# A change to a kernel

A Trainium2 kernel in raw Bass. Each change is traced through the code before it is run; then its result is given, and at the end why.

## The inputs

The reference program's inputs, by name, type and shape:

~~~text
x: float32 [4, 512, 128]
ctx_1024: float32 [4, 32, 128]
mask_1_bf0: bool [1]
L0_attn_Wq: float32 [128, 1024]
L0_attn_Wk: float32 [128, 1024]
L0_attn_Wv: float32 [128, 1024]
L0_attn_Wg: float32 [128, 1024]
L0_attn_Wa: float32 [128, 16]
L0_attn_ba: float32 [16]
L0_attn_Wo: float32 [1024, 128]
L0_attn_gn_w: float32 [1024]
L0_attn_gn_b: float32 [1024]
L0_xattn_W1: float32 [128, 128]
L0_xattn_b1: float32 [128]
L0_xattn_W2: float32 [128, 128]
L0_xattn_b2: float32 [128]
L0_xattn_W3: float32 [128, 128]
L0_ffn_Wqkv: float32 [6, 128, 3072]
L0_ffn_q_scale: float32 [6, 64]
L0_ffn_k_scale: float32 [6, 64]
L0_ffn_Wo: float32 [6, 1024, 128]
L0_ffn_ln_g: float32 [6, 128]
L0_ffn_ln_b: float32 [6, 128]
L0_ffn_W1: float32 [6, 128, 682]
L0_ffn_b1: float32 [6, 682]
L0_ffn_W2: float32 [6, 341, 128]
L0_ffn_b2: float32 [6, 128]
~~~

## The kernel

This version passes the check below. Parts that the changes do not touch are left out, as marked.

~~~python
import numpy as np
import concourse.bass as bass
from concourse import mybir
F32 = mybir.dt.float32
ALU = mybir.AluOpType
ACT = mybir.ActivationFunctionType
AX = mybir.AxisListType.X
PARTS = 128
def due(value):
    return not isinstance(value, int) or value > 0
def carver(arena):
    at = [0]
    def carve(*shape):
        n = int(np.prod(shape))
        a = at[0]
        at[0] += n
        v = arena[:, a:a + n]
        if len(shape) == 2:
            v = v.rearrange('p (a b) -> p a b', b=shape[1])
        if len(shape) == 3:
            v = v.rearrange('p (a b c) -> p a b c', b=shape[1], c=shape[2])
        return v
    return carve
def decoder(nc, io, LAYERS=6):
    BATCHES = 4
    SEQ = 512
    BLOCKS = 4
    FFN_PASSES = LAYERS * BATCHES
    ALL_BLOCKS = FFN_PASSES * BLOCKS
    def sb(name, shape):
        return nc.alloc_sbuf_tensor(name, shape, F32)
# ... lines 32 to 43 left out
    ident = sb('ident', [PARTS, PARTS])
    mean_w = sb('mean_w', [PARTS, PARTS])
    window_mask = sb('mask', [PARTS, 2, 64])
# ... lines 47 to 50 left out
    cos_part = cv(2, 1024)
    sin_part = cv(2, 1024)
    qk_norm = cv(2, 1024)
# ... lines 54 to 56 left out
    inv_norms = sb('RS', [PARTS, 2, 16])
    q_t = cv(8, 128)
    k_t = sb('KT', [PARTS, 8, 32 + 256])
    v_win = cv(2, 4, 512)
    heads = cv(1024)
    scores_sb = cv(8, 2, 64)
# ... lines 63 to 92 left out
    Z = av(64)
# ... lines 94 to 114 left out
    ctx_v = av(4, 128)
    ctx_v_batch = av(128)
    cross_p = av(4, 32)
    cross_stat = av(4)
    cross_p_t = pair_decay.rearrange('p a b -> p (a b)')[:, 0:SEQ]
    ident_bf16 = nc.alloc_sbuf_tensor('ident_bf16', [PARTS, 128], BF16)
    causal_bf16_mask = nc.alloc_sbuf_tensor('mkb', [PARTS, 128], BF16)
    psum = nc.alloc_psum_tensor('ps', [PARTS, 8, 512], F32)
    q_psum = psum[:, 0:2, :]
    k_psum = psum[:, 2:4, :]
    psum_a = psum[:, 4:6, :]
    psum_b = psum[:, 6:8, :]
    flat = lambda ap: ap.rearrange('p a b -> p (a b)')
    x_loaded = nc.alloc_semaphore('x_loaded')
    wq_loaded = nc.alloc_semaphore('wq_loaded')
    wk_loaded = nc.alloc_semaphore('wk_loaded')
    wv_loaded = nc.alloc_semaphore('wv_loaded')
    wo_loaded = nc.alloc_semaphore('wo_loaded')
    w1_loaded = nc.alloc_semaphore('w1_loaded')
    w2_loaded = nc.alloc_semaphore('w2_loaded')
    constants_loaded = nc.alloc_semaphore('constants_loaded')
    zeroed = nc.alloc_semaphore('zeroed')
    block_shifted = nc.alloc_semaphore('block_shifted')
    q_projected = nc.alloc_semaphore('q_projected')
    k_projected = nc.alloc_semaphore('k_projected')
    q_squared = nc.alloc_semaphore('q_squared')
    k_squared = nc.alloc_semaphore('k_squared')
    q_sums = nc.alloc_semaphore('q_sums')
    k_sums = nc.alloc_semaphore('k_sums')
    sums_clamped = nc.alloc_semaphore('sums_clamped')
    norms_log = nc.alloc_semaphore('norms_log')
    inverse_norms = nc.alloc_semaphore('inverse_norms')
    tables_scaled = nc.alloc_semaphore('tables_scaled')
    q_cos = nc.alloc_semaphore('q_cos')
    q_sin = nc.alloc_semaphore('q_sin')
    k_cos = nc.alloc_semaphore('k_cos')
    k_sin = nc.alloc_semaphore('k_sin')
    q_rotated = nc.alloc_semaphore('q_rotated')
    k_rotated = nc.alloc_semaphore('k_rotated')
    q_normed = nc.alloc_semaphore('q_normed')
    k_normed = nc.alloc_semaphore('k_normed')
    q_turned = nc.alloc_semaphore('q_turned')
    k_turned = nc.alloc_semaphore('k_turned')
    q_turned_copied = nc.alloc_semaphore('q_turned_copied')
    k_turned_copied = nc.alloc_semaphore('k_turned_copied')
    values_01 = nc.alloc_semaphore('values_01')
    values_23 = nc.alloc_semaphore('values_23')
    values_01_copied = nc.alloc_semaphore('values_01_copied')
    values_23_copied = nc.alloc_semaphore('values_23_copied')
    scores_ready = nc.alloc_semaphore('scores_ready')
    scores_masked = nc.alloc_semaphore('scores_masked')
    scores_max = nc.alloc_semaphore('scores_max')
    scores_shifted = nc.alloc_semaphore('scores_shifted')
    probs_exp = nc.alloc_semaphore('probs_exp')
    probs_sum = nc.alloc_semaphore('probs_sum')
    probs_inverse = nc.alloc_semaphore('probs_inverse')
    probs_ready = nc.alloc_semaphore('probs_ready')
    probs_turned = nc.alloc_semaphore('probs_turned')
    probs_turned_copied = nc.alloc_semaphore('probs_turned_copied')
    heads_turned = nc.alloc_semaphore('heads_turned')
    heads_weighed = nc.alloc_semaphore('heads_weighed')
    heads_copied = nc.alloc_semaphore('heads_copied')
    x_updated = nc.alloc_semaphore('x_updated')
    attn_weights_loaded = nc.alloc_semaphore('attn_weights_loaded')
    attn_small_loaded = nc.alloc_semaphore('attn_small_loaded')
    causal_bf16 = nc.alloc_semaphore('causal_bf16')
    batch_copied = nc.alloc_semaphore('batch_copied')
    attn_projected = nc.alloc_semaphore('attn_projected')
    attn_activated = nc.alloc_semaphore('attn_activated')
    alpha_projected = nc.alloc_semaphore('alpha_projected')
    alpha_abs = nc.alloc_semaphore('alpha_abs')
    alpha_exp = nc.alloc_semaphore('alpha_exp')
    alpha_log = nc.alloc_semaphore('alpha_log')
    alpha_positive = nc.alloc_semaphore('alpha_positive')
    alpha_softplus = nc.alloc_semaphore('alpha_softplus')
    log_alpha_ready = nc.alloc_semaphore('log_alpha_ready')
    tail_sums = nc.alloc_semaphore('tail_sums')
    tail_decays = nc.alloc_semaphore('tail_decays')
    chunk_values = nc.alloc_semaphore('chunk_values')
    chunk_values_copied = nc.alloc_semaphore('chunk_values_copied')
    segment_operand = nc.alloc_semaphore('segment_operand')
    segment_sums = nc.alloc_semaphore('segment_sums')
    segment_decays = nc.alloc_semaphore('segment_decays')
    chunk_keys = nc.alloc_semaphore('chunk_keys')
    chunk_keys_decayed = nc.alloc_semaphore('chunk_keys_decayed')
    head_sums = nc.alloc_semaphore('head_sums')
    head_decays = nc.alloc_semaphore('head_decays')
    queries_decayed = nc.alloc_semaphore('queries_decayed')
    chunk_scores = nc.alloc_semaphore('chunk_scores')
    chunk_scores_decayed = nc.alloc_semaphore('chunk_scores_decayed')
    chunk_out = nc.alloc_semaphore('chunk_out')
    chunk_out_copied = nc.alloc_semaphore('chunk_out_copied')
    state_update = nc.alloc_semaphore('state_update')
    state_ready = nc.alloc_semaphore('state_ready')
    state_decayed = nc.alloc_semaphore('state_decayed')
    state_zeroed = nc.alloc_semaphore('state_zeroed')
    norm_stats = nc.alloc_semaphore('norm_stats')
    norm_aggregated = nc.alloc_semaphore('norm_aggregated')
    group_means = nc.alloc_semaphore('group_means')
    mean_offsets = nc.alloc_semaphore('mean_offsets')
    mean_offsets_squared = nc.alloc_semaphore('mean_offsets_squared')
    group_spread = nc.alloc_semaphore('group_spread')
    group_variances = nc.alloc_semaphore('group_variances')
    group_log = nc.alloc_semaphore('group_log')
    group_inverse = nc.alloc_semaphore('group_inverse')
    group_scale = nc.alloc_semaphore('group_scale')
    group_shift = nc.alloc_semaphore('group_shift')
    group_bias = nc.alloc_semaphore('group_bias')
    heads_normed = nc.alloc_semaphore('heads_normed')
    heads_gated = nc.alloc_semaphore('heads_gated')
    attn_out = nc.alloc_semaphore('attn_out')
    ln_input = nc.alloc_semaphore('ln_input')
    ln_mean = nc.alloc_semaphore('ln_mean')
    ln_centred = nc.alloc_semaphore('ln_centred')
    ln_squared = nc.alloc_semaphore('ln_squared')
    ln_variance = nc.alloc_semaphore('ln_variance')
    ln_log = nc.alloc_semaphore('ln_log')
    ln_inverse = nc.alloc_semaphore('ln_inverse')
    ln_done = nc.alloc_semaphore('ln_done')
    ctx_keys = nc.alloc_semaphore('ctx_keys')
    ctx_keys_copied = nc.alloc_semaphore('ctx_keys_copied')
    ctx_folded = nc.alloc_semaphore('ctx_folded')
    ctx_copied = nc.alloc_semaphore('ctx_copied')
    ctx_bias = nc.alloc_semaphore('ctx_bias')
    ctx_values = nc.alloc_semaphore('ctx_values')
    ctx_values_batch = nc.alloc_semaphore('ctx_values_batch')
    cross_logits = nc.alloc_semaphore('cross_logits')
    cross_max = nc.alloc_semaphore('cross_max')
    cross_shifted = nc.alloc_semaphore('cross_shifted')
    cross_exp = nc.alloc_semaphore('cross_exp')
    cross_sum = nc.alloc_semaphore('cross_sum')
    cross_inverse = nc.alloc_semaphore('cross_inverse')
    cross_probs = nc.alloc_semaphore('cross_probs')
    cross_turned = nc.alloc_semaphore('cross_turned')
    cross_turned_copied = nc.alloc_semaphore('cross_turned_copied')
    cross_out = nc.alloc_semaphore('cross_out')
    heads_turned_copied = nc.alloc_semaphore('heads_turned_copied')
    attn_projected_out = nc.alloc_semaphore('attn_projected_out')
    x_plus_attn = nc.alloc_semaphore('x_plus_attn')
    ffn_shifted = nc.alloc_semaphore('ffn_shifted')
    ffn_mean = nc.alloc_semaphore('ffn_mean')
    ffn_centred = nc.alloc_semaphore('ffn_centred')
    ffn_squared = nc.alloc_semaphore('ffn_squared')
    ffn_variance = nc.alloc_semaphore('ffn_variance')
    ffn_log = nc.alloc_semaphore('ffn_log')
    ffn_inverse = nc.alloc_semaphore('ffn_inverse')
    ffn_normed = nc.alloc_semaphore('ffn_normed')
    ffn_input = nc.alloc_semaphore('ffn_input')
    hidden_ready = nc.alloc_semaphore('hidden_ready')
    gate_gelu = nc.alloc_semaphore('gate_gelu')
    hidden_gated = nc.alloc_semaphore('hidden_gated')
    ffn_out = nc.alloc_semaphore('ffn_out')
    out_stored = nc.alloc_semaphore('out_stored')
    HIDDEN_CHUNKS = [128, 128, 85]
    with nc.Block() as block:
        @block.sync
        def _(sp):
            sp.dma_start(x_all[:, :], io['x']).then_inc(x_loaded, 16)
            for w, k in ((w_q, 'a_wq'), (w_k, 'a_wk'), (w_v, 'a_wv'), (w_gate, 'a_wg')):
                sp.dma_start(w[:, :], io[k]).then_inc(attn_weights_loaded, 16)
# ... lines 275 to 287 left out
            def ffn_w(l):
                sp.dma_start(w_o[:, :, :], io['wo'][l].rearrange('(c p) n -> p c n', p=PARTS)).then_inc(wo_loaded, 16)
            def w1(l):
                sp.dma_start(w_1[:, :], io['w1'][l]).then_inc(w1_loaded, 16)
            def w2(l):
                sp.dma_start(w_2[:, 0:2, :], io['w2'][l, 0:256, :].rearrange('(c p) n -> p c n', p=PARTS)).then_inc(w2_loaded, 16)
                sp.dma_start(w_2[0:85, 2, :], io['w2'][l, 256:341, :]).then_inc(w2_loaded, 16)
# ... lines 295 to 318 left out
        def _(pe):
            mm = nc.tensor.matmul
            def ln(k):
                pe.wait_ge(ln_input, k + 1)
                mm(psum[:, 0, :], mean_w[:, :], normed[:, :], start=True, stop=True).then_inc(ln_mean, 1)
                pe.wait_ge(ln_squared, k + 1)
                mm(psum[:, 1, :], mean_w[:, :], spread[:, :], start=True, stop=True).then_inc(ln_variance, 1)
# ... lines 326 to 415 left out
            def cross_setup():
                pe.wait_ge(attn_small_loaded, 16 * 9)
                mm(psum[:, 0, 0:128], w_cross[:, 0, :], ctx_t, start=True, stop=True).then_inc(ctx_keys, 1)
                pe.wait_ge(ctx_keys_copied, 1)
                mm(psum[:, 1, 0:128], w_cross[:, 1, :], ctx_k, start=True, stop=True).then_inc(ctx_folded, 1)
                mm(psum[0:1, 2, 0:128], b_cross[:, 0:1], ctx_k, start=True, stop=True).then_inc(ctx_bias, 1)
                for b in range(4):
                    m = mm(psum[0:32, 3, b * 128:b * 128 + 128], ctx_t[:, b * 32:b * 32 + 32], w_cross[:, 2, :], start=True, stop=True)
                m.then_inc(ctx_values, 1)
                pe.wait_ge(ctx_copied, 3)
            def step(g, n, it, a, b, c):
                par0 = (n - 1) % 2
                nb = (n - 1) % 4
                ffn = it is not None
                def project(R, w, half):
                    return mm(R[:, half, :], x_shift[:, 32 + n * 128:32 + n * 128 + 128], w[:, half * 512:half * 512 + 512], start=True, stop=True)
                def scores(pairs):
                    for c8 in pairs:
                        for q in range(2):
                            for w in range(4):
                                kc = 32 + 128 * par0 + 32 * (w - 1)
                                m = mm(psum_a[32 * w:32 * w + 32, q, c8 * 64:c8 * 64 + 64], q_t[64 * q:64 * q + 64, c8, 32 * w:32 * w + 32], k_t[64 * q:64 * q + 64, c8, kc:kc + 64], start=True, stop=True)
                    return m
                def values(half):
                    for w in range(2):
                        if half == 0 and w == 1 and c:
                            if b:
                                if due(g):
                                    pe.wait_ge(scores_masked, g)
                            if due(g - 1):
                                pe.wait_ge(values_23_copied, g - 1)
                        col = nb * 128 + (2 * half + w) * 32
                        for par in range(2):
                            m = mm(psum_b[64 * par:64 * par + 64, w, :].rearrange('p (c d) -> p c d', d=64), x_shift[:, col:col + 64], w_v[:, :].rearrange('p (c q d) -> p q c d', q=2, d=64)[:, par], start=True, stop=True)
                    m.then_inc(values_01 if half == 0 else values_23, 1)
                def weigh(pairs):
                    for c8 in pairs:
                        for q in range(2):
                            for w in range(4):
                                m = mm(psum_a[32 * w:32 * w + 32, q, c8 * 64:c8 * 64 + 64], probs_t[64 * q:64 * q + 64, c8, 32 * w:32 * w + 32], v_win[64 * q:64 * q + 64, n % 2, w, c8 * 64:c8 * 64 + 64], start=True, stop=True)
                    return m
                def hid(k):
                    R = (q_psum, k_psum, q_psum)[k]
                    M = HIDDEN_CHUNKS[k]
                    mm(R[0:M, 0, :], w_1[:, k * 128:k * 128 + M], ffn_in[:, :], start=True, stop=True)
                    mm(R[0:M, 1, :], w_1[:, 341 + k * 128:341 + k * 128 + M], ffn_in[:, :], start=True, stop=True).then_inc(hidden_ready, 1)
                if b:
                    if due(g):
                        pe.wait_ge(q_normed, g)
                    if c:
                        if due(g - 2):
                            pe.wait_ge(heads_copied, g - 2)
                    for t in range(8):
                        m = nc.tensor.transpose(flat(psum_a)[:, t * 128:t * 128 + 128], qk_norm[:, 0, t * 128:t * 128 + 128], ident[:, :])
                    m.then_inc(q_turned, 1)
                    if due(g):
                        pe.wait_ge(k_normed, g)
                    if due(g - 2):
                        pe.wait_ge(heads_turned_copied, g - 2)
                    if isinstance(g, int) and g < 3:
# ... lines 476 to 525 left out
                if b:
                    if not a:
                        if due(g):
                            pe.wait_ge(q_turned_copied, g)
                        if due(g):
                            pe.wait_ge(k_turned_copied, g)
                    scores(range(0, 4))
                if a:
                    project(k_psum, w_k, 1).then_inc(k_projected, 1)
                if b:
                    scores(range(4, 8)).then_inc(scores_ready, 1)
                if ffn and n == 2:
                    if due(16 * (it // 4 + 1)):
# ... lines 539 to 607 left out
            pe.wait_ge(causal_bf16, 2)
            cross_setup()
            ab(0)
            with pe.Fori(1, BATCHES) as b:
                ab(b)
            pe.wait_ge(ln_done, 8)
            for g in range(4):
                step(g, g, None, True, g >= 1, g >= 2)
            for n in range(4):
                step(4 + n, n, 0, True, True, True)
            if FFN_PASSES > 2:
                with pe.Fori(1, FFN_PASSES - 1) as it:
                    for n in range(4):
# ... lines 621 to 627 left out
        def _(act):
            A = nc.scalar.activation
            LNEXP = 'natural_log_exp_and_others'
            nc.scalar.preload_act_table_set(LNEXP)
            def ln(k):
                act.wait_ge(ln_centred, k + 1)
                A(spread[:, :], centred[:, :], ACT.Square).then_inc(ln_squared, 1)
                act.wait_ge(ln_variance, k + 1)
                A(spread[:, :], psum[:, 1, :], ACT.Ln, bias=tiny[:, 0:1]).then_inc(ln_log, 1)
                act.wait_ge(ln_log, k + 1)
                A(spread[:, :], spread[:, :], ACT.Exp, scale=-0.5).then_inc(ln_inverse, 1)
            def ab(b):
                if due(8 * b):
                    act.wait_ge(heads_gated, 8 * b)
                for t in range(24):
                    act.wait_ge(attn_projected, 24 * b + t + 1)
                    if t == 0:
                        if due(4 * b):
                            act.wait_ge(chunk_scores, 4 * b)
                    if t == 8:
                        if due(4 * b):
                            act.wait_ge(chunk_keys, 4 * b)
                    A((q_act, k_act, gate_act)[t // 8][:, t % 8, :], psum[:, t % 4, :], ACT.Silu if t < 16 else ACT.Sigmoid).then_inc(attn_activated, 1)
                nc.scalar.preload_act_table_set(LNEXP)
                act.wait_ge(alpha_projected, b + 1)
                A(alpha_tmp, psum[:, 4, 0:64], ACT.Abs).then_inc(alpha_abs, 1)
                act.wait_ge(alpha_abs, b + 1)
                A(alpha_tmp, alpha_tmp, ACT.Exp, scale=-1.0).then_inc(alpha_exp, 1)
                act.wait_ge(alpha_exp, b + 1)
                A(alpha_tmp, alpha_tmp, ACT.Ln, bias=1.0).then_inc(alpha_log, 1)
                act.wait_ge(tail_sums, b + 1)
                A(tail_decay.rearrange('p a b -> p (a b)'), psum[:, 5, 0:64], ACT.Exp).then_inc(tail_decays, 1)
                for n in range(4):
                    k = 4 * b + n
                    act.wait_ge(chunk_values, k + 1)
                    if due(k):
                        act.wait_ge(state_update, k)
                    A(v_chunk, flat(psum[:, 4:6, :]), ACT.Copy).then_inc(chunk_values_copied, 1)
                    act.wait_ge(segment_sums, k + 1)
                    if due(k):
                        act.wait_ge(chunk_scores_decayed, k)
                    for j in range(2):
                        m = A(pair_decay[:, 8 * j:8 * j + 8, :], psum[:, 2 * j:2 * j + 2, :].rearrange('p a (b c) -> p (a b) c', c=128), ACT.Exp)
                    m.then_inc(segment_decays, 1)
                    act.wait_ge(head_sums, k + 1)
                    if due(k):
                        act.wait_ge(state_ready, k)
                    A(head_decay, psum[:, 4:6, :].rearrange('p a (b c) -> p (a b) c', c=128), ACT.Exp).then_inc(head_decays, 1)
                    act.wait_ge(chunk_out, k + 1)
                    if n == 0:
                        if due(b):
                            act.wait_ge(attn_out, b)
                    A(attn_heads[:, :, n * 128:n * 128 + 128], psum[:, 6:8, :].rearrange('p a (b c) -> p (a b) c', c=128), ACT.Copy).then_inc(chunk_out_copied, 1)
                act.wait_ge(group_variances, b + 1)
                A(group_vars[:, 1, :], psum[:, 1, 0:8], ACT.Ln, bias=tiny[:, 0:1]).then_inc(group_log, 1)
                act.wait_ge(group_log, b + 1)
                A(group_vars[:, 1, :], group_vars[:, 1, :], ACT.Exp, scale=-0.5).then_inc(group_inverse, 1)
                ln(2 * b)
                act.wait_ge(cross_shifted, b + 1)
                A(cross_p, cross_p, ACT.Exp, scale=1 / 32).then_inc(cross_exp, 1)
                ln(2 * b + 1)
            def step(g, n, it, a, b, c):
                ffn = it is not None
                if b:
                    if due(g):
                        act.wait_ge(q_turned, g)
                    if due(g - 1):
                        act.wait_ge(scores_ready, g - 1)
                    A(q_t[:, :, :], flat(psum_a).rearrange('p (c t) -> p c t', t=128), ACT.Copy).then_inc(q_turned_copied, 1)
                    if due(g):
                        act.wait_ge(k_turned, g)
                    par = (n - 1) % 2
                    src = flat(psum_b).rearrange('p (c t) -> p c t', t=128)
                    if par == 1:
                        A(k_t[:, :, 0:32], src[:, :, 96:128], ACT.Copy)
                    A(k_t[:, :, 32 + 128 * par:160 + 128 * par], src, ACT.Copy).then_inc(k_turned_copied, 1)
                if ffn and n == 3:
                    act.wait_ge(ffn_normed, it + 1)
                    A(ffn_in[:, :], normed[:, :], ACT.Identity, scale=layer_vecs[:, bass.ds(it // 4 * 9 + 6, 1)], bias=layer_vecs[:, bass.ds(it // 4 * 9 + 7, 1)]).then_inc(ffn_input, 1)
                if a:
                    act.wait_ge(q_projected, g + 1)
                    if due(g):
                        act.wait_ge(q_sums, g)
                    A(squares[:, 0, :], flat(q_psum), ACT.Square).then_inc(q_squared, 1)
                if c:
                    if due(g - 1):
                        act.wait_ge(probs_turned, g - 1)
                    if due(g - 2):
                        act.wait_ge(heads_weighed, g - 2)
                    A(probs_t[:, :, :], flat(psum_b).rearrange('p (c t) -> p c t', t=128), ACT.Copy).then_inc(probs_turned_copied, 1)
                if a:
                    act.wait_ge(k_projected, g + 1)
                    if due(g):
                        act.wait_ge(k_sums, g)
                    A(squares[:, 1, :], flat(k_psum), ACT.Square).then_inc(k_squared, 1)
                if b:
                    pv = (n - 1) % 2
# ... lines 725 to 729 left out
                if a:
                    act.wait_ge(sums_clamped, g + 1)
                    A(norm_logs[:, :], sq_clamped[:, :], ACT.Ln).then_inc(norms_log, 1)
                    act.wait_ge(norms_log, g + 1)
                    if due(g):
                        act.wait_ge(k_normed, g)
                    A(inv_norms[:, :, :].rearrange('p a b -> p (a b)'), norm_logs[:, :], ACT.Exp, scale=-0.5).then_inc(inverse_norms, 1)
                def gelu(k):
                    M = HIDDEN_CHUNKS[k]
                    R = (q_psum, k_psum, q_psum)[k]
                    act.wait_ge(hidden_ready, 3 * it + k + 1)
                    if k == 0:
                        if due(3 * it):
                            act.wait_ge(hidden_gated, 3 * it)
                    A(gate[0:M, k, :], R[0:M, 1, :], ACT.Gelu, bias=layer_vecs[0:M, bass.ds(it // 4 * 9 + 3 + k, 1)]).then_inc(gate_gelu, 1)
# ... lines 745 to 761 left out
                if b:
                    if due(g):
                        act.wait_ge(scores_shifted, g)
                    if due(g - 1):
                        act.wait_ge(probs_turned, g - 1)
                    A(probs[:, :, :, :], scores_sb[:, :, :, :], ACT.Exp).then_inc(probs_exp, 1)
                if ffn and n == 2:
                    act.wait_ge(ffn_centred, it + 1)
                    A(spread[:, :], centred[:, :], ACT.Square).then_inc(ffn_squared, 1)
                if c:
                    if due(g - 1):
                        act.wait_ge(heads_weighed, g - 1)
                    if due(g - 2):
                        act.wait_ge(heads_turned, g - 2)
                    A(heads.rearrange('p (c q d) -> p q c d', q=2, d=64), psum_a.rearrange('p q (c d) -> p q c d', d=64), ACT.Copy).then_inc(heads_copied, 1)
                    if due(g - 1):
                        act.wait_ge(heads_turned, g - 1)
                    nn = (n - 2) % 4
                    if nn == 0:
                        if due((g - 2) // 4):
                            act.wait_ge(attn_projected_out, (g - 2) // 4)
                    A(heads_t[:, :, nn * 128:nn * 128 + 128], flat(psum_b).rearrange('p (c t) -> p c t', t=128), ACT.Copy).then_inc(heads_turned_copied, 1)
                if ffn and n == 2:
                    act.wait_ge(ffn_variance, it + 1)
# ... lines 786 to 806 left out
        def _(dve):
            V = nc.vector
            h16 = lambda ap: ap.rearrange('p (h d) -> p h d', d=64)
            def step(g, n, it, a, b, c):
                ffn = it is not None
                if ffn and n == 3:
                    dve.wait_ge(ffn_inverse, it + 1)
                    V.tensor_tensor(normed[:, :], centred[:, :], spread[:, :], ALU.mult).then_inc(ffn_normed, 1)
                if a and n == 0:
                    ly = g // 16
                    for j in range(4):
                        t = V.tensor_tensor(rotary_tab[:, j, :, :], rotary_base[:, j, :, :], qk_scales[:, j, bass.ds(ly, 1), :].broadcast_to([PARTS, 4, 64]), ALU.mult)
                    t.then_inc(tables_scaled, 1)
                if a:
                    dve.wait_ge(tables_scaled, g // 4 + 1)
                    dve.wait_ge(q_squared, g + 1)
                    if due(g):
                        dve.wait_ge(q_normed, g)
                    src = h16(flat(q_psum))
                    V.tensor_tensor(h16(cos_part[:, 0, :]), src, rotary_tab[:, 2 * 0, n, :].unsqueeze(1).broadcast_to([PARTS, 16, 64]), ALU.mult).then_inc(q_cos, 1)
                    if due(g):
                        dve.wait_ge(q_rotated, g)
                    V.tensor_tensor(h16(sin_part[:, 0, :])[:, :, 0:32], src[:, :, 32:64], rotary_tab[:, 2 * 0 + 1, n, 0:32].unsqueeze(1).broadcast_to([PARTS, 16, 32]), ALU.mult)
                    V.tensor_tensor(h16(sin_part[:, 0, :])[:, :, 32:64], src[:, :, 0:32], rotary_tab[:, 2 * 0 + 1, n, 32:64].unsqueeze(1).broadcast_to([PARTS, 16, 32]), ALU.mult).then_inc(q_sin, 1)
                    if due(g):
                        dve.wait_ge(sums_clamped, g)
                    V.tensor_reduce(sq_sums[:, 0, :], h16(squares[:, 0, :]), AX, ALU.add).then_inc(q_sums, 1)
                    dve.wait_ge(k_squared, g + 1)
                    if due(g):
                        dve.wait_ge(k_normed, g)
                    src = h16(flat(k_psum))
                    V.tensor_tensor(h16(cos_part[:, 1, :]), src, rotary_tab[:, 2 * 1, n, :].unsqueeze(1).broadcast_to([PARTS, 16, 64]), ALU.mult).then_inc(k_cos, 1)
                    if due(g):
                        dve.wait_ge(k_rotated, g)
                    V.tensor_tensor(h16(sin_part[:, 1, :])[:, :, 0:32], src[:, :, 32:64], rotary_tab[:, 2 * 1 + 1, n, 0:32].unsqueeze(1).broadcast_to([PARTS, 16, 32]), ALU.mult)
                    V.tensor_tensor(h16(sin_part[:, 1, :])[:, :, 32:64], src[:, :, 0:32], rotary_tab[:, 2 * 1 + 1, n, 32:64].unsqueeze(1).broadcast_to([PARTS, 16, 32]), ALU.mult).then_inc(k_sin, 1)
                    if b:
                        if due(g):
                            dve.wait_ge(scores_ready, g)
                        if due(g - 1):
                            dve.wait_ge(probs_exp, g - 1)
                        mk = window_mask[:, 0 if (n - 1) % 4 == 0 else 1, :].unsqueeze(1).unsqueeze(1).broadcast_to([PARTS, 2, 8, 64])
                        V.tensor_tensor(scores_sb[:, :, :, :].rearrange('p c q k -> p q c k'), psum_a.rearrange('p q (c k) -> p q c k', k=64), mk, ALU.add).then_inc(scores_masked, 1)
                    V.tensor_reduce(sq_sums[:, 1, :], h16(squares[:, 1, :]), AX, ALU.add).then_inc(k_sums, 1)
                    dve.wait_ge(q_sums, g + 1)
                    dve.wait_ge(k_sums, g + 1)
                    if due(g):
                        dve.wait_ge(norms_log, g)
                    V.tensor_scalar(sq_clamped[:, :], sq_sums[:, :, :].rearrange('p a b -> p (a b)'), 1e-24, None, ALU.max).then_inc(sums_clamped, 1)
                if b and (not a):
                    if due(g):
                        dve.wait_ge(scores_ready, g)
                    if due(g - 1):
                        dve.wait_ge(probs_exp, g - 1)
                    mk = window_mask[:, 0 if (n - 1) % 4 == 0 else 1, :].unsqueeze(1).unsqueeze(1).broadcast_to([PARTS, 2, 8, 64])
                    V.tensor_tensor(scores_sb[:, :, :, :].rearrange('p c q k -> p q c k'), psum_a.rearrange('p q (c k) -> p q c k', k=64), mk, ALU.add).then_inc(scores_masked, 1)
                if ffn and n == 2:
                    dve.wait_ge(attn_projected_out, it + 1)
                    xc = x_all[:, bass.ds(it % 4 * 512, 512)]
                    V.tensor_tensor(xc, q_psum[:, 0, :], xc, ALU.add).then_inc(x_plus_attn, 1)
                if b:
                    if due(g):
                        dve.wait_ge(scores_masked, g)
                    V.tensor_reduce(row_max[:, :].rearrange('p (c q) -> p c q', q=2), scores_sb[:, :, :, :], AX, ALU.max).then_inc(scores_max, 1)
                    if due(g):
                        dve.wait_ge(scores_max, g)
                    s3 = scores_sb[:, :, :, :].rearrange('p c q k -> p (c q) k')
                    V.tensor_tensor(s3, s3, row_max[:, :].unsqueeze(2).broadcast_to([PARTS, 16, 64]), ALU.subtract).then_inc(scores_shifted, 1)
                def hh(k):
                    M = HIDDEN_CHUNKS[k]
                    R = (q_psum, k_psum, q_psum)[k]
                    dve.wait_ge(gate_gelu, 3 * it + k + 1)
                    if k == 0:
                        if due(it):
                            dve.wait_ge(ffn_out, it)
                    V.scalar_tensor_tensor(out=hidden[0:M, k, :], in0=R[0:M, 0, :], scalar=layer_vecs[0:M, bass.ds(it // 4 * 9 + k, 1)], in1=gate[0:M, k, :], op0=ALU.add, op1=ALU.mult).then_inc(hidden_gated, 1)
                if ffn and n == 3:
                    hh(0)
                if a:
                    dve.wait_ge(q_rotated, g + 1)
                    dve.wait_ge(inverse_norms, g + 1)
                    if due(g):
                        dve.wait_ge(q_turned, g)
                    V.tensor_tensor(h16(qk_norm[:, 0, :]), h16(cos_part[:, 0, :]), inv_norms[:, 0, :].unsqueeze(2).broadcast_to([PARTS, 16, 64]), ALU.mult).then_inc(q_normed, 1)
                    if ffn and n == 3:
                        hh(1)
                    dve.wait_ge(k_rotated, g + 1)
                    dve.wait_ge(inverse_norms, g + 1)
                    if due(g):
                        dve.wait_ge(k_turned, g)
                    V.tensor_tensor(h16(qk_norm[:, 1, :]), h16(cos_part[:, 1, :]), inv_norms[:, 1, :].unsqueeze(2).broadcast_to([PARTS, 16, 64]), ALU.mult).then_inc(k_normed, 1)
                elif ffn and n == 3:
                    hh(1)
# ... lines 900 to 906 left out
                if b:
                    if due(g):
                        dve.wait_ge(probs_exp, g)
                    V.tensor_reduce(row_sum[:, :].rearrange('p (c q) -> p c q', q=2), probs[:, :, :, :], AX, ALU.add).then_inc(probs_sum, 1)
                    if due(g):
                        dve.wait_ge(probs_sum, g)
# ... lines 913 to 915 left out
                if ffn and n == 3:
                    dve.wait_ge(ffn_out, it + 1)
                    xc = x_all[:, bass.ds(it % 4 * 512, 512)]
                    V.scalar_tensor_tensor(out=xc, in0=k_psum[:, 0, :], scalar=layer_vecs[:, bass.ds(it // 4 * 9 + 8, 1)], in1=xc, op0=ALU.add, op1=ALU.add).then_inc(x_updated, 1)
            def ln(k, dst, dst2=None):
                dve.wait_ge(ln_mean, k + 1)
                V.tensor_tensor(centred[:, :], normed[:, :], psum[:, 0, :], ALU.subtract).then_inc(ln_centred, 1)
                dve.wait_ge(ln_inverse, k + 1)
                V.tensor_tensor(dst, centred[:, :], spread[:, :], ALU.mult).then_inc(ln_done, 1)
            def ab(b):
                V.tensor_copy(x_batch[:, :], x_all[:, bass.ds(b * 512, 512)]).then_inc(batch_copied, 1)
# ... lines 927 to 931 left out
                dve.wait_ge(alpha_log, b + 1)
                V.tensor_tensor(alpha_soft, alpha_soft, alpha_tmp, ALU.add).then_inc(alpha_softplus, 1)
                dve.wait_ge(alpha_softplus, b + 1)
                V.tensor_scalar(log_alpha, alpha_soft, -1.0, None, ALU.mult).then_inc(log_alpha_ready, 1)
                for n in range(4):
                    k = 4 * b + n
# ... lines 938 to 940 left out
                    if due(k):
                        dve.wait_ge(state_update, k)
                    V.tensor_tensor(k_decayed.rearrange('p (h d) -> p h d', d=64), flat(psum[:, 6:8, :]).rearrange('p (h d) -> p h d', d=64), tail_decay[:, n, :].unsqueeze(2).broadcast_to([PARTS, 16, 64]), ALU.mult).then_inc(chunk_keys_decayed, 1)
                    dve.wait_ge(head_decays, k + 1)
                    if due(k):
                        dve.wait_ge(chunk_out, k)
                    V.tensor_tensor(q_decayed, q_act[:, :, nn], head_decay, ALU.mult).then_inc(queries_decayed, 1)
                    dve.wait_ge(chunk_scores, k + 1)
                    dve.wait_ge(segment_decays, k + 1)
# ... lines 950 to 954 left out
                    if n > 0:
                        if due(k):
                            dve.wait_ge(state_ready, k)
                    V.tensor_tensor(state, state, head_decay[:, :, 127:128].broadcast_to([PARTS, 8, 64]), ALU.mult).then_inc(state_decayed, 1)
                    dve.wait_ge(state_update, k + 1)
                    dve.wait_ge(state_decayed, k + 1)
                    V.tensor_tensor(state, state, psum[:, 4, :].rearrange('p (c d) -> p c d', d=64), ALU.add).then_inc(state_ready, 1)
                dve.wait_ge(chunk_out_copied, 4 * b + 4)
                for c in range(8):
# ... lines 964 to 974 left out
                dve.wait_ge(mean_offsets, b + 1)
                V.tensor_tensor(group_tmp[:, 8:16], group_tmp[:, 0:8], group_tmp[:, 0:8], ALU.mult).then_inc(mean_offsets_squared, 1)
                dve.wait_ge(mean_offsets_squared, b + 1)
                V.tensor_tensor(group_vars[:, 0, :], group_tmp[:, 8:16], chan_mean_var[:, :, 1], ALU.add).then_inc(group_spread, 1)
                dve.wait_ge(group_inverse, b + 1)
                V.tensor_tensor(group_tmp[:, 24:32], group_vars[:, 1, :], norm_affine[:, 0, :], ALU.mult).then_inc(group_scale, 1)
                dve.wait_ge(group_scale, b + 1)
                V.tensor_tensor(group_tmp[:, 32:40], group_tmp[:, 24:32], group_tmp[:, 16:24], ALU.mult).then_inc(group_shift, 1)
                dve.wait_ge(group_shift, b + 1)
                V.tensor_tensor(group_tmp[:, 40:48], norm_affine[:, 1, :], group_tmp[:, 32:40], ALU.subtract).then_inc(group_bias, 1)
                dve.wait_ge(group_bias, b + 1)
                for c in range(8):
                    V.tensor_scalar(attn_heads[:, c, :], attn_heads[:, c, :], group_tmp[:, 24 + c:25 + c], group_tmp[:, 40 + c:41 + c], ALU.mult, ALU.add).then_inc(heads_normed, 1)
                    dve.wait_ge(heads_normed, 8 * b + c + 1)
                    V.tensor_tensor(attn_heads[:, c, :], attn_heads[:, c, :], gate_act[:, c, :], ALU.mult).then_inc(heads_gated, 1)
                dve.wait_ge(attn_out, b + 1)
                V.tensor_tensor(normed[:, :], x_batch[:, :], psum[:, 2, :], ALU.add).then_inc(ln_input, 1)
                ln(2 * b, x_batch[:, :])
                dve.wait_ge(cross_logits, b + 1)
                V.tensor_reduce(cross_stat, psum[:, 3, 0:128].rearrange('p (a b) -> p a b', b=32), AX, ALU.max).then_inc(cross_max, 1)
                dve.wait_ge(cross_max, b + 1)
                V.tensor_tensor(cross_p, psum[:, 3, 0:128].rearrange('p (a b) -> p a b', b=32), cross_stat.unsqueeze(2).broadcast_to([PARTS, 4, 32]), ALU.subtract).then_inc(cross_shifted, 1)
                dve.wait_ge(cross_exp, b + 1)
                V.tensor_reduce(cross_stat, cross_p, AX, ALU.add).then_inc(cross_sum, 1)
                dve.wait_ge(cross_sum, b + 1)
                V.reciprocal(cross_stat, cross_stat).then_inc(cross_inverse, 1)
                dve.wait_ge(cross_inverse, b + 1)
                V.tensor_tensor(cross_p, cross_p, cross_stat.unsqueeze(2).broadcast_to([PARTS, 4, 32]), ALU.mult).then_inc(cross_probs, 1)
                V.tensor_copy(ctx_v_batch[0:32, :], ctx_v[0:32, bass.ds(b, 1), :].rearrange('p a b -> p (a b)')).then_inc(ctx_values_batch, 1)
                dve.wait_ge(cross_turned, b + 1)
                V.tensor_copy(cross_p_t[0:32, :], psum[0:32, 4, :]).then_inc(cross_turned_copied, 1)
                dve.wait_ge(cross_out, b + 1)
                V.tensor_tensor(normed[:, :], x_batch[:, :], psum[:, 5, :], ALU.add).then_inc(ln_input, 1)
                ln(2 * b + 1, x_all[:, bass.ds(b * 512, 512)])
                dve.wait_ge(ln_done, 2 * b + 2)
                V.tensor_copy(x_residual[:, bass.ds(b * 512, 512)], x_all[:, bass.ds(b * 512, 512)]).then_inc(x_updated, 1)
            def cross_setup():
                dve.wait_ge(ctx_keys, 1)
                V.tensor_scalar(ctx_k, psum[:, 0, 0:128], b_cross[:, 1:2], None, ALU.add).then_inc(ctx_keys_copied, 1)
                dve.wait_ge(ctx_folded, 1)
                V.tensor_copy(ctx_k_folded, psum[:, 1, 0:128]).then_inc(ctx_copied, 1)
                dve.wait_ge(ctx_bias, 1)
                V.tensor_copy(ctx_k_bias[0:1, :], psum[0:1, 2, 0:128]).then_inc(ctx_copied, 1)
                dve.wait_ge(ctx_values, 1)
                V.tensor_copy(ctx_v[0:32, :, :], psum[0:32, 3, :].rearrange('p (a b) -> p a b', b=128)).then_inc(ctx_copied, 1)
            dve.wait_ge(constants_loaded, 16 * 9)
            dve.wait_ge(x_loaded, 16)
            dve.wait_ge(attn_small_loaded, 16 * 9)
            V.tensor_copy(ident_bf16[:, :], ident[:, :]).then_inc(causal_bf16, 1)
            V.tensor_scalar(causal_bf16_mask[:, :], triangles[:, 0, :], -1.0, 1e+30, ALU.add, ALU.mult).then_inc(causal_bf16, 1)
            cross_setup()
            dve.wait_ge(ctx_copied, 3)
            ab(0)
            with dve.Fori(1, BATCHES) as b:
                ab(b)
            for g in range(4):
# ... lines 1031 to 1039 left out
            for b in range(4):
# ... lines 1041 to 1043 left out
                dve.wait_ge(x_updated, FFN_PASSES + 4)
                V.tensor_tensor(normed[:, :], x_all[:, b * 512:b * 512 + 512], x_residual[:, b * 512:b * 512 + 512], ALU.add).then_inc(ln_input, 1)
                ln(o, x_all[:, b * 512:b * 512 + 512])
        @block.gpsimd
        def _(pool):
            U = nc.gpsimd
# ... lines 1050 to 1053 left out
            def stage(g, n):
                bt = g // 4
                o = bt % 4 * 512
                if due(g - 3 + 1):
                    pool.wait_ge(values_23, g - 3 + 1)
                pool.wait_ge(x_updated, bt + 1)
                U.tensor_copy(x_shift[0:64, 32 + n * 128:160 + n * 128], x_all[0:64, bass.ds(o + n * 128, 128)]).then_inc(block_shifted, 1)
                k = 1 if n == 0 else 0
                pool.wait_ge(block_shifted, g * 2 + 1)
                U.tensor_copy(x_shift[64:128, 32 + n * 128 + k:160 + n * 128], x_all[64:128, bass.ds(o + n * 128 + k - 1, 128 - k)]).then_inc(block_shifted, 1)
            def step(g, n, it, a, b, c, st):
                if a:
                    pool.wait_ge(block_shifted, 2 * g + 2)
                    pool.wait_ge(q_cos, g + 1)
                    pool.wait_ge(q_sin, g + 1)
                    U.tensor_tensor(cos_part[:, 0, :], cos_part[:, 0, :], sin_part[:, 0, :], ALU.add).then_inc(q_rotated, 1)
                    pool.wait_ge(k_cos, g + 1)
                    pool.wait_ge(k_sin, g + 1)
                    U.tensor_tensor(cos_part[:, 1, :], cos_part[:, 1, :], sin_part[:, 1, :], ALU.add).then_inc(k_rotated, 1)
                elif b and FFN_PASSES > 1:
                    pool.wait_ge(block_shifted, 2 * g + 2)
                if b:
                    if due(g):
                        pool.wait_ge(probs_inverse, g)
                    e3 = probs[:, :, :, :].rearrange('p c q k -> p (c q) k')
                    U.tensor_tensor(e3, e3, row_inv[:, :].unsqueeze(2).broadcast_to([PARTS, 16, 64]), ALU.mult).then_inc(probs_ready, 1)
                if st:
                    pool.wait_ge(k_rotated, g + 1)
                    if due(g):
                        pool.wait_ge(probs_ready, g)
                    stage(g + 1, (n + 1) % 4)
# ... lines 1085 to 1087 left out
            def ab(b):
                for n in range(4):
                    k = 4 * b + n
                    pool.wait_ge(log_alpha_ready, b + 1)
                    if due(k):
                        pool.wait_ge(segment_sums, k)
                    U.tensor_tensor(seg_operand, triangles[:, 0, :].unsqueeze(1).broadcast_to([PARTS, 16, 128]), log_alpha[:, n * 16:n * 16 + 16].unsqueeze(2).broadcast_to([PARTS, 16, 128]), ALU.mult).then_inc(segment_operand, 1)
            ab(0)
            with pool.Fori(1, BATCHES) as b:
# ... lines 1097 to 1133 left out
def layout(a, LAYERS=6):
    layer_vecs = np.zeros((128, LAYERS, 9), np.float32)
    for l in range(LAYERS):
        for k, M in enumerate((128, 128, 85)):
            layer_vecs[:M, l, k] = a['L0_ffn_b1'][l, k * 128:k * 128 + M]
            layer_vecs[:M, l, 3 + k] = a['L0_ffn_b1'][l, 341 + k * 128:341 + k * 128 + M]
        layer_vecs[:, l, 6] = a['L0_ffn_ln_g'][l]
        layer_vecs[:, l, 7] = a['L0_ffn_ln_b'][l]
        layer_vecs[:, l, 8] = a['L0_ffn_b2'][l]
    sw = lambda v: np.concatenate([v[:, 32:], v[:, :32]], 1).copy()
    c = np.ascontiguousarray
    return dict(shape_constants(), x=c(a['x'].reshape(2048, 128).T), vec=layer_vecs.reshape(128, -1), qs=a['L0_ffn_q_scale'], qs_sw=sw(a['L0_ffn_q_scale']), ks=a['L0_ffn_k_scale'], ks_sw=sw(a['L0_ffn_k_scale']), wqkv=a['L0_ffn_Wqkv'], wo=a['L0_ffn_Wo'], w1=a['L0_ffn_W1'], w2=a['L0_ffn_W2'], a_wq=a['L0_attn_Wq'], a_wk=a['L0_attn_Wk'], a_wv=a['L0_attn_Wv'], a_wg=a['L0_attn_Wg'], a_wo=a['L0_attn_Wo'], a_wa=a['L0_attn_Wa'], a_ba=a['L0_attn_ba'].reshape(1, 16), a_gn=c(np.stack([a['L0_attn_gn_w'], a['L0_attn_gn_b']]).reshape(2, 8, 128).transpose(2, 0, 1)), ctx=c(a['ctx_1024'].reshape(128, 128).T), x_w=c(np.stack([a['L0_xattn_W2'].T, a['L0_xattn_W1'], a['L0_xattn_W3'].T], 1)), x_b=c(np.stack([a['L0_xattn_b1'], a['L0_xattn_b2']], 1)))
def kernel(**inputs):
# ... lines 1147 to 1152 left out
    io = {name[3:]: nc.dram_tensor(name, a.shape, _mybir.dt.from_np(a.dtype), kind="ExternalInput").ap()
          for name, a in arrays.items()}
    io["out"] = nc.dram_tensor("out_0_dram", (128, 2048), _mybir.dt.from_np(_np.dtype("float32")), kind="ExternalOutput").ap()
# ... lines 1156 to 1160 left out
~~~

## The check

Each version is built for the chip and then run in the instruction-level simulator with its race detector on. The run must end, and the outputs must be finite and agree with the reference within bounds. A version can fail by a data race, a semaphore race, a deadlock, NaN or inf, wrong values, a read of memory that it has not written, or a refusal by the build. The simulator fills memory that was never written with NaN and refuses most reads of bytes that still belong to an earlier tile.

## Change 1, to the kernel above

~~~diff
--- before.py
+++ after.py
@@ -118,6 +118,7 @@
     cross_stat = av(4)
     cross_p_t = pair_decay.rearrange('p a b -> p (a b)')[:, 0:SEQ]
     ident_bf16 = nc.alloc_sbuf_tensor('ident_bf16', [PARTS, 128], BF16)
+    window_bf16 = nc.alloc_sbuf_tensor('wmb', [PARTS, 2, 64], BF16)
     causal_bf16_mask = nc.alloc_sbuf_tensor('mkb', [PARTS, 128], BF16)
     psum = nc.alloc_psum_tensor('ps', [PARTS, 8, 512], F32)
     q_psum = psum[:, 0:2, :]
@@ -151,7 +152,6 @@
     k_sin = nc.alloc_semaphore('k_sin')
     q_rotated = nc.alloc_semaphore('q_rotated')
     k_rotated = nc.alloc_semaphore('k_rotated')
-    q_normed = nc.alloc_semaphore('q_normed')
     k_normed = nc.alloc_semaphore('k_normed')
     q_turned = nc.alloc_semaphore('q_turned')
     k_turned = nc.alloc_semaphore('k_turned')
@@ -265,6 +265,7 @@
     hidden_gated = nc.alloc_semaphore('hidden_gated')
     ffn_out = nc.alloc_semaphore('ffn_out')
     out_stored = nc.alloc_semaphore('out_stored')
+    mask_ready = nc.alloc_semaphore('mask_ready')
     HIDDEN_CHUNKS = [128, 128, 85]
     with nc.Block() as block:
         @block.sync
@@ -429,12 +430,15 @@
                 ffn = it is not None
                 def project(R, w, half):
                     return mm(R[:, half, :], x_shift[:, 32 + n * 128:32 + n * 128 + 128], w[:, half * 512:half * 512 + 512], start=True, stop=True)
+                def masks():
+                    for q in range(2):
+                        mm(psum_a[:, q, :].rearrange('p (c k) -> p c k', k=64), ident_bf16[:, :], window_bf16[:, 0 if nb == 0 else 1, :].unsqueeze(1).broadcast_to([PARTS, 8, 64]), start=True, stop=False, skip_group_check=True)
                 def scores(pairs):
                     for c8 in pairs:
                         for q in range(2):
                             for w in range(4):
                                 kc = 32 + 128 * par0 + 32 * (w - 1)
-                                m = mm(psum_a[32 * w:32 * w + 32, q, c8 * 64:c8 * 64 + 64], q_t[64 * q:64 * q + 64, c8, 32 * w:32 * w + 32], k_t[64 * q:64 * q + 64, c8, kc:kc + 64], start=True, stop=True)
+                                m = mm(psum_a[32 * w:32 * w + 32, q, c8 * 64:c8 * 64 + 64], q_t[64 * q:64 * q + 64, c8, 32 * w:32 * w + 32], k_t[64 * q:64 * q + 64, c8, kc:kc + 64], start=False, stop=True, skip_group_check=True)
                     return m
                 def values(half):
                     for w in range(2):
@@ -461,12 +465,14 @@
                     mm(R[0:M, 1, :], w_1[:, 341 + k * 128:341 + k * 128 + M], ffn_in[:, :], start=True, stop=True).then_inc(hidden_ready, 1)
                 if b:
                     if due(g):
-                        pe.wait_ge(q_normed, g)
+                        pe.wait_ge(q_rotated, g)
+                    if isinstance(g, int) and g < 4 and due(g - 1):
+                        pe.wait_ge(scores_masked, g - 1)
                     if c:
                         if due(g - 2):
                             pe.wait_ge(heads_copied, g - 2)
                     for t in range(8):
-                        m = nc.tensor.transpose(flat(psum_a)[:, t * 128:t * 128 + 128], qk_norm[:, 0, t * 128:t * 128 + 128], ident[:, :])
+                        m = nc.tensor.transpose(flat(psum_a)[:, t * 128:t * 128 + 128], cos_part[:, 0, t * 128:t * 128 + 128], ident[:, :])
                     m.then_inc(q_turned, 1)
                     if due(g):
                         pe.wait_ge(k_normed, g)
@@ -529,6 +535,7 @@
                             pe.wait_ge(q_turned_copied, g)
                         if due(g):
                             pe.wait_ge(k_turned_copied, g)
+                    masks()
                     scores(range(0, 4))
                 if a:
                     project(k_psum, w_k, 1).then_inc(k_projected, 1)
@@ -611,6 +618,7 @@
             with pe.Fori(1, BATCHES) as b:
                 ab(b)
             pe.wait_ge(ln_done, 8)
+            pe.wait_ge(mask_ready, 1)
             for g in range(4):
                 step(g, g, None, True, g >= 1, g >= 2)
             for n in range(4):
@@ -733,6 +741,8 @@
                     act.wait_ge(norms_log, g + 1)
                     if due(g):
                         act.wait_ge(k_normed, g)
+                    if b and due(g):
+                        act.wait_ge(scores_masked, g)
                     A(inv_norms[:, :, :].rearrange('p a b -> p (a b)'), norm_logs[:, :], ACT.Exp, scale=-0.5).then_inc(inverse_norms, 1)
                 def gelu(k):
                     M = HIDDEN_CHUNKS[k]
@@ -821,7 +831,7 @@
                     dve.wait_ge(tables_scaled, g // 4 + 1)
                     dve.wait_ge(q_squared, g + 1)
                     if due(g):
-                        dve.wait_ge(q_normed, g)
+                        dve.wait_ge(q_turned, g)
                     src = h16(flat(q_psum))
                     V.tensor_tensor(h16(cos_part[:, 0, :]), src, rotary_tab[:, 2 * 0, n, :].unsqueeze(1).broadcast_to([PARTS, 16, 64]), ALU.mult).then_inc(q_cos, 1)
                     if due(g):
@@ -843,10 +853,11 @@
                     if b:
                         if due(g):
                             dve.wait_ge(scores_ready, g)
+                        if due(g):
+                            dve.wait_ge(inverse_norms, g)
                         if due(g - 1):
                             dve.wait_ge(probs_exp, g - 1)
-                        mk = window_mask[:, 0 if (n - 1) % 4 == 0 else 1, :].unsqueeze(1).unsqueeze(1).broadcast_to([PARTS, 2, 8, 64])
-                        V.tensor_tensor(scores_sb[:, :, :, :].rearrange('p c q k -> p q c k'), psum_a.rearrange('p q (c k) -> p q c k', k=64), mk, ALU.add).then_inc(scores_masked, 1)
+                        V.tensor_tensor(scores_sb[:, :, :, :].rearrange('p c q k -> p q c k'), psum_a.rearrange('p q (c k) -> p q c k', k=64), inv_norms[:, 0, :].rearrange('p (c q) -> p q c', q=2).unsqueeze(3).broadcast_to([PARTS, 2, 8, 64]), ALU.mult).then_inc(scores_masked, 1)
                     V.tensor_reduce(sq_sums[:, 1, :], h16(squares[:, 1, :]), AX, ALU.add).then_inc(k_sums, 1)
                     dve.wait_ge(q_sums, g + 1)
                     dve.wait_ge(k_sums, g + 1)
@@ -856,10 +867,11 @@
                 if b and (not a):
                     if due(g):
                         dve.wait_ge(scores_ready, g)
+                    if due(g):
+                        dve.wait_ge(inverse_norms, g)
                     if due(g - 1):
                         dve.wait_ge(probs_exp, g - 1)
-                    mk = window_mask[:, 0 if (n - 1) % 4 == 0 else 1, :].unsqueeze(1).unsqueeze(1).broadcast_to([PARTS, 2, 8, 64])
-                    V.tensor_tensor(scores_sb[:, :, :, :].rearrange('p c q k -> p q c k'), psum_a.rearrange('p q (c k) -> p q c k', k=64), mk, ALU.add).then_inc(scores_masked, 1)
+                    V.tensor_tensor(scores_sb[:, :, :, :].rearrange('p c q k -> p q c k'), psum_a.rearrange('p q (c k) -> p q c k', k=64), inv_norms[:, 0, :].rearrange('p (c q) -> p q c', q=2).unsqueeze(3).broadcast_to([PARTS, 2, 8, 64]), ALU.mult).then_inc(scores_masked, 1)
                 if ffn and n == 2:
                     dve.wait_ge(attn_projected_out, it + 1)
                     xc = x_all[:, bass.ds(it % 4 * 512, 512)]
@@ -883,11 +895,6 @@
                 if ffn and n == 3:
                     hh(0)
                 if a:
-                    dve.wait_ge(q_rotated, g + 1)
-                    dve.wait_ge(inverse_norms, g + 1)
-                    if due(g):
-                        dve.wait_ge(q_turned, g)
-                    V.tensor_tensor(h16(qk_norm[:, 0, :]), h16(cos_part[:, 0, :]), inv_norms[:, 0, :].unsqueeze(2).broadcast_to([PARTS, 16, 64]), ALU.mult).then_inc(q_normed, 1)
                     if ffn and n == 3:
                         hh(1)
                     dve.wait_ge(k_rotated, g + 1)
@@ -1021,6 +1028,7 @@
             dve.wait_ge(x_loaded, 16)
             dve.wait_ge(attn_small_loaded, 16 * 9)
             V.tensor_copy(ident_bf16[:, :], ident[:, :]).then_inc(causal_bf16, 1)
+            V.tensor_copy(window_bf16[:, :, :], window_mask[:, :, :]).then_inc(mask_ready, 1)
             V.tensor_scalar(causal_bf16_mask[:, :], triangles[:, 0, :], -1.0, 1e+30, ALU.add, ALU.mult).then_inc(causal_bf16, 1)
             cross_setup()
             dve.wait_ge(ctx_copied, 3)
~~~

### Trace

1. The diff, in order.
   - A buffer `window_bf16`, [128, 2, 64] BF16, is added (256 bytes per partition).
   - Semaphore `q_normed` is removed and `mask_ready` is added.
   - PE gains `masks()`: two bf16 matmuls over banks 4 and 5 with `start=True`. `scores` becomes `start=False`.
   - The PE transposes wait for `q_rotated` (plus `scores_masked` for literal g < 4) and read `cos_part[:, 0]` instead of `qk_norm[:, 0]`.
   - `masks()` is called before `scores(range(0, 4))`, and PE waits for `mask_ready` before the first step.
   - ACT waits for `scores_masked` g before overwriting `inv_norms`.
   - DVE's `q_cos` waits for `q_turned` g.
   - The two masked-score adds become multiplies by `inv_norms[:, 0, :]`, behind `inverse_norms` g.
   - The q normalisation block is deleted, and a DVE copy fills `window_bf16`.

2. New buffer and semaphores. `BF16` already types `ident_bf16`. The copy reads `window_mask` after `dve.wait_ge(constants_loaded, 16 * 9)`, and its completion raises `mask_ready` to 1. PE waits for 1 before step 0, and the first `masks()` comes in step 1. The growth is 256 bytes and the semaphore count is unchanged. Every printed user of `q_normed` (PE wait, DVE wait, DVE increment) is edited. The new copy sits between the two `causal_bf16` increments, and that count still reaches 2.

3. Is `masks()` legal? Both operands are BF16 in SBUF. The output `psum_a[:, q, :]` is 128 partitions by 512 fp32, exactly one bank. The moving view is [128, 8, 64] with step 0 over 8, which is 512 columns. Stationary identity times mask puts `window_mask[p, sel, k]` at row p, repeated per c. The selector `nb == 0`, with `nb = (n - 1) % 4`, matches the old `(n - 1) % 4 == 0`. The mask values come from a left-out function. Finite values survive 0 times mask; an infinite one would not, and the printed lines do not settle that.

4. Does the accumulation keep the mask? The Trainium skill's PSUM page says a first matmul clears the bits of its bank over the quadrants it writes and sets those of its columns, and that later matmuls without the flag add where the bit is set. `masks()` covers four quadrants and 512 columns of banks 4 and 5. `scores` writes rows 32w to 32w+31, bank 4 + q, columns 64·c8 to 64·c8+63. Could a `start=True` write fall in between? Between the two halves only `project(k_psum, w_k, 1)` runs, in bank 3. `values` targets banks 6 and 7, and `weigh` needs probabilities made later. The bits stay set, so each element becomes mask plus raw score.

5. Can two PE row tiles collide in one bank? Score matmuls with q = 0 use rows 0-63 and bank 4; q = 1 uses rows 64-127 and bank 5. Each mask matmul occupies all rows, so it shares rows with whichever score matmul follows, and TensorE matmuls start and complete in program order. The halves of the array keep separate banks.

6. WAR on `psum_a` at `masks()`. ACT reads the turned q there in a single instruction that raises `q_turned_copied`. With `a` false that wait is printed directly above. With `a` true it lies in left-out lines; the old `scores` at the same point both needed `q_t` and overwrote `psum_a`. Nothing is inserted ahead of that point, and the mask has the same single ACT reader to follow.

7. Transposes overwrite `psum_a` at the head of step g. The old `q_normed` wait carried DVE's read of the scores of step g-1.
   - g = 1: there are no scores yet, and `due(0)` is false.
   - g = 2: PE waits `scores_masked` 1. The count is g after step g, so this is the step 1 read.
   - g = 3: waits 2; `heads_copied` 1 covers the weighed heads.
   - g = 4 and later: `c` is true in step g-1, and `values(0)` there waited `scores_masked` g-1. The weighed output is covered by `heads_copied` g-2.

   The wait `k_normed` g, later on DVE than the deleted one, still precedes the k transposes and what follows, so only the q transposes lost cover, and these waits replace it.

8. Lifetime of `cos_part[:, 0]`. Pool sums into it after `q_cos` and `q_sin` and raises `q_rotated` to g+1. PE in step g+1 waits for that count. DVE refills it in step g+1 only after `q_turned` g+1, raised by the last transpose. For g = 1: `q_rotated` 1, transposes, `q_turned` 1, then DVE writes. PE itself waited for Pool, so Pool's earlier write is ordered as well. `sin_part` keeps its own `q_rotated` g wait.

9. Could the earlier `q_turned` wait deadlock? In step g, PE transposes need `q_rotated` g, `scores_masked` up to g-1 and `heads_copied` g-2, all produced in step g-1. DVE already needed `q_squared` g+1, hence PE's projection of step g, which the printed order places after these transposes. No edge returns to DVE's step g.

10. Arithmetic. Old: normalise q per token and head, turn, multiply, add the mask. New: (mask + raw score) times the query's inverse norm. Score row 32w + i is query token 32w + i of the block, the same partition as its norm. Head 2·c8 + q matches `'p (c q) -> p q c'`, since each 128-column transpose holds heads 2t and 2t+1, and q selects rows 64q. Unmasked entries have mask 0, so they match apart from rounding. Masked entries gain a positive factor and stay large negative for ordinary norms; the clamp 1e-24 bounds the factor at 1e12, reached only by a nearly zero q. Overflow would need that together with a very large mask.

11. Operand shape of the multiply: in1 has free steps (1, 2, 0) over 2, 8, 64, three free dimensions, as the unchanged permuted output has (64, 128, 1). The only PSUM input is `psum_a`, so the one-PSUM-input limit holds. Both SBUF operands start at partition 0.

12. `inv_norms` across steps. DVE in step g waits `inverse_norms` g, raised by ACT in step g-1, and reads block g-1's norms. ACT in step g rewrites them after `scores_masked` g and `k_normed` g. For g = 1: read at 1, `scores_masked` becomes 1, then ACT writes. Is there a cycle? ACT already waits `sums_clamped` g+1, which DVE issues after the multiply, so no new dependency arises. In the trailing step without `a`, `inverse_norms` stands at the last block's count and no rewrite follows.

13. `hh(1)` now follows `hh(0)` without the q block. It waits on `gate_gelu` itself, and `k_normed` retains its own `inverse_norms` g+1 wait.

14. Weighing. The riskiest access is the q transpose, reading `cos_part` and overwriting `psum_a` without `q_normed`; it closes with `pe.wait_ge(q_rotated, g)`, the literal-g `scores_masked` wait and DVE's `q_turned` wait. Residual doubt lies in the unseen mask values and the left-out PE waits. The forecast is a pass.

Verdict before the run: it passes the check (chance of passing: 84 in 100).

### Result

The version passed the check. It also gave the right result on a Trainium2 chip.

## Why change 1 passed

A near version failed with a data race:

~~~text
PsumBankConflict: PSUM bank conflict (core 0): PE WRITE(ps) and the earlier DVE READ(ps) both use PSUM bank 4, partitions 0-31, and nothing orders them: the earlier instruction is DVE instruction #361 and engine PE is only synchronized with DVE instructions through #356.
Prior Instruction I-5232 : DVE TensorTensor wait:S[inverse_norms]>=1 out=[dt.float32@work_set+14336:[[30900, 128], [64, 2], [128, 8], [1, 64]]] in=[dt.float32@ps_set+2048:[[4096, 128], [1, 1024]], dt.float32@RS_set:[[32, 128], [1, 2], [2, 8], [0, 64]]] op=AluOpType.mult  update:S[scores_masked]++1
[cut]
~~~

From that version to this one:

~~~diff
--- before.py
+++ after.py
@@ -467,4 +467,6 @@
                     if due(g):
                         pe.wait_ge(q_rotated, g)
+                    if isinstance(g, int) and g < 4 and due(g - 1):
+                        pe.wait_ge(scores_masked, g - 1)
                     if c:
                         if due(g - 2):
~~~

The easiest place to break was the head of PE's `step`. The transposes overwrite `psum_a` (banks 4 and 5), which DVE reads when it makes the previous block's scores. Before the change, `pe.wait_ge(q_normed, g)` covered that read: DVE raised `q_normed` later in its queue than the masked-score add. Its replacement, `pe.wait_ge(q_rotated, g)`, follows Pool, and of DVE's signals Pool's sum there waits only for `q_cos` and `q_sin`, which DVE issues before the multiply. So for early blocks `pe.wait_ge(scores_masked, g - 1)` under `g < 4` restores the order.

The near version lacks exactly those two lines. Its message names a PE write and the earlier DVE multiply, waiting `inverse_norms>=1` and raising `scores_masked`, in bank 4, partitions 0-31. That multiply belongs to step 1, so the unordered write is likely a step 2 q transpose. From g = 4 the wait in `values(0)` of the preceding step, where `c` is true, supplies the order.

The deciding rule is that PE's overwrite must be ordered after DVE's read. The message states this, and the Trainium skill's PSUM page agrees that two engines in one bank and quadrant at once collide. The other risk, mask accumulation, holds because no printed `start=True` write enters banks 4 or 5 between `masks()` and the scores.

The trace in hindsight. The forecast was right. Step 7 decided it: it found that the deleted `q_normed` wait had covered the score read, and matched g = 2, g = 3 and later blocks to the waits that replace it. No step's conclusion is false, but one reason in step 4 is: `weigh` does not need probabilities made later. In step g it uses those of the scores of step g-1, since ACT fills `probs_t` before that step's own `Exp`; what keeps it out is the printed order, with only `project` between the score halves. Step 6 rested on left-out lines for the case with `a` true, and step 3 left the mask values open; the pass settles both for the simulator, and the chip run gave the right result. Step 10's case of a nearly zero q was not run as far as the result shows.

To carry over. When a change swaps a semaphore wait for one raised by another engine, list every access the old wait ordered through queue position, PSUM reads included, and check the first unrolled trips as well as the steady state.
